# A change to a kernel

A Trainium2 kernel in raw Bass. Each change is traced through the code before it is run; then its result is given, and at the end why.

## The inputs

From the reference program:

~~~python
kernel_name = 'mk_vit_tower_d1_tok_img1024_r4_f1b3a9'
~~~

The reference program's inputs, by name, type and shape:

~~~text
x: float32 [32, 3, 96, 96]
L0_tok_W: float32 [256, 768]
L0_tok_b: float32 [256]
L0_tok_class_token: float32 [1, 1, 256]
L0_tok_pos_embedding: float32 [1, 37, 256]
L0_attn_ln1_w: float32 [256]
L0_attn_ln1_b: float32 [256]
L0_attn_q_w: float32 [256, 256]
L0_attn_q_b: float32 [256]
L0_attn_k_w: float32 [256, 256]
L0_attn_k_b: float32 [256]
L0_attn_v_w: float32 [256, 256]
L0_attn_v_b: float32 [256]
L0_attn_o_w: float32 [256, 256]
L0_attn_o_b: float32 [256]
L0_attn_ln2_w: float32 [256]
L0_attn_ln2_b: float32 [256]
L0_attn_fc_w: float32 [1024, 256]
L0_attn_fc_b: float32 [1024]
L0_attn_proj_w: float32 [256, 1024]
L0_attn_proj_b: float32 [256]
L0_ffn_gate_w: float32 [16, 256]
L0_ffn_Wg: float32 [16, 1024, 256]
L0_ffn_Wu: float32 [16, 1024, 256]
L0_ffn_Wd: float32 [16, 256, 1024]
L0_ffn_Sg: float32 [512, 256]
L0_ffn_Su: float32 [512, 256]
L0_ffn_Sd: float32 [256, 512]
~~~

## The kernel

This version passes the check below. Parts that the changes do not touch are left out, as marked.

~~~python
from contextlib import ExitStack
import numpy as np
import concourse.bass as bass
from concourse import mybir
P = 128
IMAGES, GRID, PATCH_K = 32, 36, 768
SEQ = GRID + 1
T = IMAGES * SEQ
TILES = -(-T // P)
TP = TILES * P
D = 256
KC = D // P
TKC = PATCH_K // P
H, HD = 16, 16
HH = H // 2
MLP = 1024
MC = MLP // P
# ... lines 18 to 21 left out
SH = 512
SC = SH // P
ROW = D + E
BASE = SEQ + 2
# ... lines 26 to 28 left out
ROUNDS = BITS // RBITS
NOWHERE = 4096.0
PAIRS = MC // 2
WGU = 2 * KC * MLP
WEX = WGU + MC * D
# ... lines 34 to 41 stand in the diff
B_QKV, B_O, B_PROJ, BIASES = 0, 3 * D, 4 * D, 5 * D
PARTS = (0, 32, 64)
BP = PARTS[-1] + 1
K_ID, K_TRI = 0, P
# ... lines 46 to 50 left out
K_STEP = K_SAME + P
KCOLS = K_STEP + ROUNDS
F32 = mybir.dt.float32
BF16 = mybir.dt.bfloat16
F16 = mybir.dt.float16
I32 = mybir.dt.int32
U32 = mybir.dt.uint32
# ... lines 58 to 60 left out
class Step:
    def __init__(self, i, c):
        self.i, self.c, self.par = i, c, c % 2
    @property
    def n(self):
        return self.i * 2 + self.c
    @property
    def half(self):
        return self.i + self.c // 2
    def off(self, k):
        return Step(self.i, self.c + k)
    def times(self, per, plus):
        return self.i * (2 * per) + (self.c * per + plus)
def vit_tower(nc, patches, sel, wtok, base, wqkv, bias, wo, wfc, wproj, cols, gate,
              wsh, wsd, wex, consts, out):
    with ExitStack() as ctx:
        def sb(name, shape, dt=F32):
            return ctx.enter_context(nc.sbuf_tensor(name, shape, dt))
        def sem(name):
            return ctx.enter_context(nc.semaphore(name))
        bank = [ctx.enter_context(nc.psum_tensor(f"bank{n}", [P, 512], F32)) for n in range(8)]
# ... lines 82 to 87 left out
        def ps_tok(t):
            return bank[7 if t % 2 and t < TILES - 1 else 0]
# ... lines 90 to 94 left out
        rows = nc.dram_tensor("token_rows", (TP, ROW), F32).ap()
        parts = nc.dram_tensor("bias_parts", (len(PARTS), BIASES), BF16).ap()
        kst = sb("kst", [P, KCOLS])
        ident = kst[:, K_ID:K_ID + P]
        colc = sb("colc", [P, COLS])
        nhalf = sb("nhalf", [P, 1])
        tri_b = sb("tri_b", [P, P], BF16)
        ones_b = sb("ones_b", [P, P], BF16)
        wtok_s = sb("wtok_s", [P, TKC, D])
        base_s = sb("base_s", [BASE, D])
# ... lines 105 to 107 left out
        bias_s = sb("bias_s", [BP, BIASES], BF16)
        wo_s = sb("wo_s", [P, KC, D])
        wfc_s = sb("wfc_s", [P, KC, MLP])
        wproj_s = sb("wproj_s", [P, MC, D])
        gate_s = sb("gate_s", [P, KC, E])
        wsh_s = sb("wsh_s", [P, KC, 2 * SH])
# ... lines 114 to 120 stand in the diff
        total, less, spread = sb("total", [P, 3, TILES]), sb("less", [P, 3, TILES]), sb("spread", [P, 3, TILES])
        beside = sb("beside", [P, D])
        tmp = sb("tmp", [P, 6])
        rstd = sb("rstd", [P, 4])
        shift = sb("shift", [P, 3])
# ... lines 126 to 130 left out
        x2_16 = [sb(f"x2_16{b}", [P, KC, P], F16) for b in range(2)]
# ... lines 132 to 138 left out
        hsh_s = sb("hsh_s", [P, TP])
# ... lines 140 to 145 left out
        yT = sb("yT", [P, KC, TP])
# ... lines 147 to 168 left out
        warm = sb("warm", [1, 2])
        slot = sb("slot", [HC, E, 2], U32)
        gel_sh = sb("gel_sh", [P, 512])
        flat3 = lambda t: t[:].rearrange("p k n -> p (k n)")
        hshT = [flat3(wtok_s)[:, 0:TP], flat3(wqkv_s)[:, 0:TP], wex_s[1][:, WGU:WGU + TP], hsh_s[:]]
# ... lines 174 to 179 stand in the diff
            if par == 0:
                return as16((wfc_s, wproj_s)[part])[:, piece * n16:(piece + 1) * n16]
            if part == 0:
                return as16(wsh_s)[:, piece * n16:(piece + 1) * n16]
            if piece < 6:
                return as16(wtok_s)[:, piece * n16:(piece + 1) * n16]
            return as16(wqkv_s)[:, (piece - 6) * n16:(piece - 5) * n16]
        slot_g = [sb(f"slot_g{b}_{k}", [HR, 1], U32) for b in range(2) for k in range(2)]
        slot_s = [sb(f"slot_s{b}_{k}", [HR, 1], U32) for b in range(2) for k in range(2)]
        assert T + 2 * (HR - HC) <= TP
        weight = [sb(f"weight{b}_{k}", [HC, 1]) for b in range(2) for k in range(2)]
        xg = [sb(f"xg{b}_{k}", [HR, ROW]) for b in range(2) for k in range(2)]
        taken = 0
        def part(n):
            nonlocal taken
            taken += n
            assert taken <= SCRATCH
            return scratch[:, taken - n:taken]
        xgT = [part(KC * C).rearrange("p (k c) -> p k c", k=KC) for _ in range(2)]
        x16 = [[part(KC * C // 2).bitcast(F16).rearrange("p (k c) -> p k c", k=KC) for _ in range(2)] for _ in range(2)]
        gel = [part(2 * C) for _ in range(2)]
        hexT = part(MC * C).rearrange("p (m c) -> p m c", m=MC)
        eoT = part(KC * C).rearrange("p (k c) -> p k c", k=KC)
        eo_all = part(4 * D)[0:HR]
# ... lines 204 to 209 stand in the diff
        score_out = sem("score_out")
        init_out = sem("init_out")
        spare_made, eo_cleared = sem("spare_made"), sem("eo_cleared")
        ones_made, casts_made, bias_made = sem("ones_made"), sem("casts_made"), sem("bias_made")
        bias_out, bias_in = sem("bias_out"), sem("bias_in")
        tok_done, h_copied = sem("tok_done"), sem("h_copied")
        a_stats, a_shift, a_rstd, x0_made, xh_made = sem("a_stats"), sem("a_shift"), sem("a_rstd"), sem("x0_made"), sem("xh_made")
        xh_turned, xnT_made = sem("xh_turned"), sem("xnT_made")
# ... lines 218 to 229 left out
        v_passed, a_passed, p_passed = sem("v_passed"), sem("a_passed"), sem("p_passed")
# ... lines 231 to 252 left out
        width = lambda lo: min(SPAN, T - lo)
        rows_of = lambda t: min(P, T - t * P)
        SHARED = [(lo, m) for lo in range(0, TP, SPAN) for m in range(SC)]
# ... lines 256 to 261 left out
        HIDE = {r: [j for j in range(EARLY, len(SHARED)) if done_by(r - 1) < 4 * (j - EARLY + 1) <= done_by(r) or
                    (r == 1 and 4 * (j - EARLY + 1) <= done_by(0))] if r else [] for r in range(ROUNDS)}
        assert sum(len(h) for h in HIDE.values()) == len(SHARED) - EARLY
# ... lines 265 to 279 stand in the diff
            def load_gu(s, e):
                sp.dma_start(wex_s[s.par][:, 0:WGU], wex[e, :, 0:WGU]).then_inc(gu_in[s.par], 16)
            def load_dn(s, e):
                sp.dma_start(wex_s[s.par][:, WGU:WEX], wex[e, :, WGU:WEX]).then_inc(dn_in[s.par], 16)
            def store_y(s):
# ... lines 285 to 298 stand in the diff
            sp.dma_start(wsd_s[:], wsd).then_inc(w_in["moe"], 16)
# ... lines 300 to 305 stand in the diff
            sp.wait_ge(scores_made, 1)
            sp.dma_start(rows[:, D:ROW].rearrange("(t p) e -> p t e", p=P), score[:]).then_inc(score_out, 16)
            sp.wait_ge(sd_done, TILES)
            load_dn(Step(0, 1), 1)
            for t in range(0, TILES, 2):
                sp.wait_ge(init_made, t + 2)
                sp.dma_start(out[t * P:(t + 2) * P, :].rearrange("(t p) d -> p t d", p=P), h_all[:, t:t + 2, :]).then_inc(init_out, 16)
            def next_gu(s):
                sp.wait_ge(wlo_made, s.times(HALVES, -HALVES))
                load_gu(s, s.n)
            def next_dn(s):
                sp.wait_ge(down_done, s.times(1, -1))
                load_dn(s, s.n)
            next_gu(Step(0, 2))
            with sp.Fori(0, E // 2 - 2) as i:
                for u in (2, 3):
                    next_gu(Step(i, u + 1))
                    next_dn(Step(i, u))
            next_gu(Step(0, E - 1))
            next_dn(Step(0, E - 2))
# ... lines 326 to 336 stand in the diff
                gp.sem_inc(p_passed, 1)
                gp.tensor_scalar(tmp[:, k:k + 1], squares, 1 / D, EPS, ALU.mult, ALU.add).then_inc(p_chain, 1)
                gp.wait_ge(p_chain, base_count(1))
                return gp.tensor_tensor(rstd[:, k:k + 1], tmp[:, k:k + 1], nhalf[:], ALU.pow)
            def shift_of(k, t, at):
                gp.wait_ge(p_chain, at(2))
                return gp.tensor_tensor(shift[:, k:k + 1], rstd[:, k:k + 1], less[:, k, t:t + 1], ALU.mult)
            def norm_c(s, at):
                gp.wait_ge(c_stats, s.times(1, 1))
                gp.wait_ge(x2_made, s.times(1, 0))
                inverse_root(1, spread[:, 1, s.n:s.n + 1], at).then_inc(p_chain, 1)
                shift_of(1, s.n, at).then_inc(c_rstd, 1)
            def norm_a(s, at):
                gp.wait_ge(a_stats, s.times(1, 1))
                gp.wait_ge(xh_made, s.times(1, 0))
                inverse_root(0, spread[:, 0, s.n:s.n + 1], at).then_inc(p_chain, 1)
                shift_of(0, s.n, at).then_inc(a_shift, 1)
                gp.tensor_tensor(tmp[:, 4:5], rstd[:, 0:1], rstd[:, 0:1], ALU.mult).then_inc(p_chain, 1)
                gp.wait_ge(p_chain, at(3))
                gp.tensor_tensor(tmp[:, 5:6], tmp[:, 4:5], spread[:, 0, s.n:s.n + 1], ALU.mult).then_inc(p_chain, 1)
                gp.wait_ge(p_chain, at(4))
                inverse_root(3, tmp[:, 5:6], lambda k: at(4 + k)).then_inc(a_rstd, 1)
            def norm_f(s, at):
                gp.wait_ge(f_stats, s.times(1, 1))
                gp.wait_ge(y_made, s.times(1, 0))
                inverse_root(2, spread[:, 2, s.n:s.n + 1], at).then_inc(p_chain, 1)
                shift_of(2, s.n, at).then_inc(f_rstd, 1)
            def rest_of_fc(b):
                lo, hi = b * nfc // 2, (b + 1) * nfc // 2
                gp.wait_ge(fchi_made, b + 1)
                gp.tensor_tensor(wfc16[1][:, lo:hi], wfc_raw[:, lo:hi], wfc16[0][:, lo:hi], ALU.subtract).then_inc(fclo_made, 1)
            def rest_of_x2(s):
                gp.wait_ge(x2hi_made, s.times(1, 1))
                gp.tensor_tensor(x2_16[1][:], x2T[:], x2_16[0][:], ALU.subtract).then_inc(x2lo_made, 1)
            def sum_hx(s):
                gp.wait_ge(x1_made, s.times(1, 1))
                gp.wait_ge(h2_made, s.times(1, 0))
                gp.tensor_tensor(hx[:], h_all[:, s.n, :], x_all[:, s.n, :], ALU.add).then_inc(hx_made, 1)
            count = 0
            def after(n):
                nonlocal count
# ... lines 378 to 384 stand in the diff
                if t + 2 < TILES:
                    norm_a(s.off(2), after(5))
                if t == 0:
# ... lines 388 to 398 stand in the diff
            sum_hx(Step(0, TILES - 1))
            norm_f(Step(0, TILES - 2), after(2))
            norm_f(Step(0, TILES - 1), after(2))
# ... lines 402 to 411 left out
            def scatter(s, k):
# ... lines 413 to 417 left out
                gp.indirect_dma_start(out, bass.IndirectOffsetOnAxis(slot_s[b][:], 0), eo[b], None,
                                      compute_op=ALU.add).then_inc(scattered, 16)
# ... lines 420 to 441 left out
        def _(act):
            def load_exp():
                act.activation(warm[:, 1:2], warm[:, 0:1], ACT.Exp)
# ... lines 445 to 453 stand in the diff
            def squares(k, t, src, done):
                nonlocal means
                means += 1
                act.sem_inc(a_passed, 1)
                act.activation(less[:, k, t:t + 1], total[:, k, t:t + 1], ACT.Copy, scale=-1 / D).then_inc(mean_made, 1)
                act.wait_ge(mean_made, means)
                act.sem_inc(a_passed, 1)
                act.activation(beside[:], src, ACT.Square, bias=less[:, k, t:t + 1],
# ... lines 462 to 468 stand in the diff
                act.wait_ge(o_done, s.times(1, 1))
                act.activation(x_all[:, s.n, :], ps_o[:, 0:D], ACT.Copy, accum_out=total[:, 1, s.n:s.n + 1]).then_inc(x1_made, 1)
            def squares_c(s):
                act.wait_ge(x1_made, s.times(1, 1))
                squares(1, s.n, x_all[:, s.n, :], c_stats)
            def squares_f(s):
                act.wait_ge(h2_made, s.times(1, 1))
                squares(2, s.n, h_all[:, s.n, :], f_stats)
            def norm(dst, src, k, done):
                act.sem_inc(a_passed, 1)
                act.activation(dst, src, ACT.Identity, scale=rstd[:, k:k + 1], bias=shift[:, k:k + 1]).then_inc(done, 1)
            def norm_a(s):
                act.wait_ge(a_shift, s.times(1, 1))
                norm(x_all[:, s.n, :], h_all[:, s.n, :], 0, x0_made)
# ... lines 483 to 485 left out
            def norm_f(s, has_older=True):
                act.wait_ge(f_rstd, s.times(1, 1))
                if has_older:
                    act.wait_ge(y_out[s.par], s.half * 16)
                norm(y_s[s.par][:], h_all[:, s.n, :], 2, y_made)
            def scale_xh(s):
                act.wait_ge(a_rstd, s.times(1, 1))
                act.wait_ge(x0_made, s.times(1, 1))
                act.sem_inc(a_passed, 1)
                act.activation(xh[s.par][:], x_all[:, s.n, :], ACT.Copy, scale=rstd[:, 3:4]).then_inc(xh_made, 1)
            def affine(dst, src, col, w, b):
                for k in range(KC):
                    last = act.activation(dst[:, k, :], src[:, k * P:(k + 1) * P], ACT.Identity,
                                          scale=col[:, w + k:w + k + 1], bias=col[:, b + k:b + k + 1])
                return last
            def halve_fc():
                act.wait_ge(w_in["fc"], 16)
                for b in range(2):
                    lo, hi = b * nfc // 2, (b + 1) * nfc // 2
                    act.activation(wfc16[0][:, lo:hi], wfc_raw[:, lo:hi], ACT.Copy, scale=SPLIT)
                    act.activation(wfc_raw[:, lo:hi], wfc_raw[:, lo:hi], ACT.Copy, scale=SPLIT).then_inc(fchi_made, 1)
            def turn_xn(s):
                act.wait_ge(xh_turned, s.times(1, 1))
                affine(xnT, ps_xn, colc, COL_LN1W, COL_LN1B).then_inc(xnT_made, 1)
            def negate_qk(s):
                act.wait_ge(qk_done, s.times(1, 1))
                act.wait_ge(qk_made, s.times(1, 0))
                act.activation(neg[:], ps_qk[:], ACT.Relu, scale=-1.0).then_inc(neg_made, 1)
            def exp_qk(s):
                act.wait_ge(neg_made, s.times(1, 1))
                act.activation(expo[:], neg[:], ACT.Exp, scale=-1.0).then_inc(exp_made, 1)
            def copy_v(s):
                act.wait_ge(v_done, s.times(1, 1))
                act.activation(vx[s.par][:].rearrange("p j e -> p (j e)"), ps_v[:, 0:D], ACT.Copy).then_inc(v_made, 1)
            def turn_attn(s):
                act.wait_ge(num_done, s.times(2, 2))
                act.activation(attnT[:].rearrange("p k t -> p (k t)"), ps_at, ACT.Copy).then_inc(attnT_made, 1)
            def turn_x2(s):
# ... lines 524 to 526 left out
                act.activation(x2_16[0][:], x2T[:], ACT.Copy).then_inc(x2hi_made, 1)
            def gelu(s, groups=(0, 1)):
                for g in groups:
                    act.wait_ge(fc_done, s.times(2, g + 1))
                    for k in range(4):
                        m = 4 * g + k
                        last = act.activation(hidT[:, m, :], ps_fc[g][:, k * P:(k + 1) * P], ACT.Gelu, scale=1 / (SPLIT * XSPLIT),
                                              bias=colc[:, COL_FCB + m:COL_FCB + m + 1])
                    last.then_inc(hid_made, 1)
            def turn_y(s):
# ... lines 537 to 552 stand in the diff
            turn_xn(Step(0, 1))
            copy_h(Step(0, 3))
            def gelu_shared(j):
                act.wait_ge(sgu_done, j + 1)
# ... lines 557 to 561 left out
            def turn(t, soon=(), late_on=()):
# ... lines 563 to 567 left out
                if t + 1 < TILES:
                    copy_v(s.off(1))
# ... lines 570 to 590 left out
                if t + 2 < TILES:
                    norm_a(s.off(2))
# ... lines 593 to 631 left out
            for b in range(len(ps_scoreT)):
                act.wait_ge(score_turned, b + 1)
                lo = b * 512
                n = min(512, T - lo)
                act.activation(scoreT[:, lo:lo + n], ps_scoreT[b][:, 0:n], ACT.Copy).then_inc(scoreT_made, 1)
            def split_w(s, pieces):
                for n in pieces:
                    if n == 0:
                        act.wait_ge(gu_in[s.par], s.half * 16 + 16)
                        act.sem_inc(a_passed, 1)
                    act.activation(w16(s.par, 0, n), wex_s[s.par][:, n * n16:(n + 1) * n16], ACT.Copy, scale=SPLIT).then_inc(whi_made, 1)
# ... lines 643 to 647 left out
            def turn_x(s):
                act.wait_ge(x_turned, s.times(1, 1))
                act.activation(xgT[s.par].rearrange("p k c -> p (k c)"), ps_xt[:, 0:KC * C],
                               ACT.Copy, scale=SPLIT).then_inc(xgT_made, 1)
                act.activation(x16[s.par][0].rearrange("p k c -> p (k c)"), ps_xt[:, 0:KC * C],
                               ACT.Copy, scale=SPLIT).then_inc(xhi_made, 1)
            def gelu_e(s, p):
                act.wait_ge(egu_done, s.times(PAIRS, p + 1))
                act.activation(gel[p % 2], ps_gate[p % 2][:, 0:2 * C], ACT.Gelu,
                               scale=1 / SPLIT ** 2).then_inc(egel_made, 1)
            def copy_eoT(s):
                act.wait_ge(down_done, s.times(1, 1))
                for k in range(KC):
                    last = act.activation(eoT[:, k, :], ps_down[k][:, 0:C], ACT.Copy)
# ... lines 662 to 675 left out
            with act.Fori(0, E // 2 - 1) as i:
                expert(Step(i, 1), False, False)
                expert(Step(i, 2), False, False)
            expert(Step(0, E - 1), False, True)
# ... lines 680 to 685 stand in the diff
            for n in range(len(PARTS)):
                ve.tensor_copy(bpart[:, n, :], src[:]).then_inc(bias_made, 1)
                step += 1
                if n < len(PARTS) - 1:
                    ve.wait_ge(bias_made, step)
                    ve.tensor_tensor(brest[:], src[:], bpart[:, n, :], ALU.subtract).then_inc(bias_made, 1)
# ... lines 692 to 698 stand in the diff
            def heads(ap, g):
                return ap.rearrange("p (h d) -> p h d", d=HD)[:, g * HH:(g + 1) * HH]
            def qk_product(s, g, dst):
                q = heads(qk[s.par][:, 0:D], g).unsqueeze(2).to_broadcast([P, HH, H, HD])
                k = qk[s.par][:, D:2 * D].rearrange("p (j d) -> p j d", d=HD).unsqueeze(1).to_broadcast([P, HH, H, HD])
                ve.tensor_tensor(dst.rearrange("p (h j d) -> p h j d", h=HH, j=H), q, k, ALU.mult).then_inc(v_chain, 1)
            def qk_sum(s, g, src, at):
                ve.wait_ge(v_chain, at)
                ve.tensor_reduce(qkt[:, g * HH:(g + 1) * HH, :], src.rearrange("p (h j d) -> p h j d", h=HH, j=H),
                                 AX, ALU.add).then_inc(v_chain, 1)
            def normalise(s, at):
                ve.wait_ge(v_chain, at)
                ve.tensor_tensor(qkt[:], qkt[:], rden[:].unsqueeze(2).to_broadcast([P, H, H]), ALU.mult).then_inc(v_chain, 1)
            def v_product(s, g, dst, at):
# ... lines 713 to 716 left out
                ve.tensor_tensor(dst.rearrange("p (j h e) -> p j h e", j=H, h=HH), a, v, ALU.mult).then_inc(prod_made, 1)
            def add_mlp(s):
                ve.wait_ge(proj_done, s.times(1, 1))
                ve.wait_ge(hx_made, s.times(1, 1))
                ve.scalar_tensor_tensor(h_all[:, s.n, :], ps_proj[:, 0:D], 1.0, hx[:], ALU.mult, ALU.add,
                                        accum_out=total[:, 2, s.n:s.n + 1]).then_inc(h2_made, 1)
            def combine(s):
                ve.wait_ge(exp_made, s.times(1, 1))
                ve.scalar_tensor_tensor(qk[s.par][:], ps_qk[:], 0.0, expo[:], ALU.max, ALU.add).then_inc(qk_made, 1)
            combine(Step(0, 0))
            def shared_hidden(j):
                lo, m = SHARED[j]
                ve.wait_ge(sgel_made, j + 1)
                n = width(lo)
                ve.tensor_tensor(hshT[m][:, lo:lo + n], ps_shared(j)[:, SPAN:SPAN + n],
                                 gel_sh[:, (j % 2) * SPAN:(j % 2) * SPAN + n], ALU.mult).then_inc(shid_made, 1)
            chain = 0
            def after(n):
                nonlocal chain
                chain += n
                base = chain - n
                return lambda k: base + k
            def turn(t):
# ... lines 740 to 755 left out
                ve.tensor_reduce(den[:], qkt[:], AX, ALU.add).then_inc(v_chain, 1)
# ... lines 757 to 785 left out
            ve.tensor_tensor(score[:], lg, mx[:].unsqueeze(2).to_broadcast([P, TILES, E]), ALU.subtract).then_inc(centred, 1)
# ... lines 787 to 789 left out
            for lo in range(0, TILES, 4):
                hi = min(lo + 4, TILES)
                by = [P, hi - lo, WAYS, E]
                ve.tensor_tensor(ways[:, lo:hi], score[:, lo:hi].unsqueeze(2).to_broadcast(by),
                                 sums[:, lo:hi].unsqueeze(2).unsqueeze(3).to_broadcast(by), ALU.mult).then_inc(ways_made, 1)
# ... lines 795 to 800 left out
            def split_w(s, pieces):
                for n in pieces:
                    ve.wait_ge(whi_made, s.times(HALVES, n + 1))
                    ve.sem_inc(v_passed, 1)
                    ve.scalar_tensor_tensor(w16(s.par, 1, n), wex_s[s.par][:, n * n16:(n + 1) * n16], SPLIT, w16(s.par, 0, n),
                                            ALU.mult, ALU.subtract).then_inc(wlo_made, 1)
            def split_x(s):
                ve.wait_ge(xhi_made, s.times(1, 1))
                ve.tensor_tensor(x16[s.par][1], xgT[s.par], x16[s.par][0], ALU.subtract).then_inc(xlo_made, 1)
            def shared_out(t):
                ve.wait_ge(sd_done, (t | 1) + 1)
                n = rows_of(t)
                ve.tensor_tensor(h_all[0:n, t, :], ps_sd[t % 8][0:n], h_all[0:n, t, :], ALU.add).then_inc(init_made, 1)
# ... lines 814 to 891 left out
            def hidden(s, p):
                ve.wait_ge(egel_made, s.times(PAIRS, p + 1))
                ve.scalar_tensor_tensor(hexT[:, 2 * p:2 * p + 2, :].rearrange("p m c -> p (m c)"), ps_up[p % 2][:, 0:2 * C],
                                        1 / SPLIT ** 2, gel[p % 2], ALU.mult, ALU.mult).then_inc(ehid_made, 1)
            def take_weight(s):
                if not (isinstance(s.n, int) and s.n < 2):
                    ve.wait_ge(eo_made, s.times(2, -2))
                ve.wait_ge(row_in[s.par], s.half * 32 + 32)
                for k in range(2):
                    ve.tensor_copy(weight[2 * s.par + k][:], xg[2 * s.par + k][0:HC, bass.ds(s.n + D, 1)]).then_inc(weight_made, 1)
            def weigh(s):
# ... lines 903 to 908 left out
                for k in range(2):
                    ve.tensor_scalar(eo[2 * s.par + k][0:HC], ps_ot[0:HC, k * D:(k + 1) * D],
                                     weight[2 * s.par + k][:], None, ALU.mult).then_inc(eo_made, 1)
# ... lines 912 to 938 left out
        def _(pe):
            def turn_two(dst, src, done):
                for k in range(KC):
                    last = pe.transpose(dst[:, k * P:(k + 1) * P], src[:, k * P:(k + 1) * P], ident)
                last.then_inc(done, 1)
            def add_bias(dst, lo, n):
# ... lines 945 to 957 stand in the diff
                    pe.wait_ge(v_made, s.times(1, 0))
                turn_two(ps_xn, xh[s.par], xh_turned)
            def project_qk(s):
                if not (isinstance(s.n, int) and s.n == 0):
                    pe.wait_ge(qk_made, s.times(1, 0))
                add_bias(ps_qk, B_QKV, 2 * D)
                for k in range(KC):
                    last = pe.matmul(ps_qk[:], xnT[:, k, :], wqkv_s[:, k, 0:2 * D], start=False, stop=(k == KC - 1))
                last.then_inc(qk_done, 1)
            def project_v(s):
                pe.wait_ge(xnT_made, s.times(1, 1))
# ... lines 969 to 972 left out
            def project_attn(s):
# ... lines 974 to 979 left out
                pe.matmul(ps_o[:, 0:D], ident, x_all[:, s.n, :], start=False, stop=False)
# ... lines 981 to 987 left out
            def mlp(s):
                pe.wait_ge(x2hi_made, s.times(1, 1))
                products = [(k, 0, 0) for k in range(KC)] + [(k, 1, 0) for k in range(KC)] + [(k, 0, 1) for k in range(KC)]
                for m in range(MC):
                    for n, (k, a, b) in enumerate(products):
                        if m == 0 and n == 2 * KC:
                            pe.wait_ge(x2lo_made, s.times(1, 1))
                        last = pe.matmul(ps_fc[m // 4][:, (m % 4) * P:(m % 4 + 1) * P],
                                         wfc16[a][:, k * MLP + m * P:k * MLP + (m + 1) * P], x2_16[b][:, k, :],
                                         start=(n == 0), stop=(n == len(products) - 1))
# ... lines 998 to 1011 left out
            def sum_values(s, groups=(0, 1)):
                if s.n >= 2:
                    pe.wait_ge(x2T_made, s.n if s.n == TILES - 1 else s.n - 1)
                for g in groups:
                    pe.wait_ge(prod_made, s.times(2, g + 1))
                    for j in range(H):
                        last = pe.matmul(ps_at[:, g * P:(g + 1) * P], (prod[s.par], late)[g][:, j * P:(j + 1) * P], ident,
                                         is_transpose=True, start=(j == 0), stop=(j == H - 1))
                    last.then_inc(num_done, 1)
            def shared_gate_up(j):
                lo, m = SHARED[j]
# ... lines 1023 to 1028 left out
                for x in range(2):
                    for k in range(KC):
                        last = pe.matmul(ps_shared(j)[:, x * SPAN:x * SPAN + width(lo)],
                                         wsh_s[:, k, x * SH + m * P:x * SH + (m + 1) * P], yT[:, k, lo:lo + width(lo)],
# ... lines 1033 to 1041 left out
            def early(*blocks):
                for j in blocks:
                    for _ in shared_gate_up(j):
                        pass
            def keep_busy(n):
                for _ in range(n):
# ... lines 1048 to 1064 stand in the diff
            def turn(t, soon=(), late_on=()):
                s = Step(0, t)
                if t >= 1:
                    sum_values(s.off(-1), (0,))
# ... lines 1069 to 1077 left out
                if t + 1 < TILES:
                    project_qk(s.off(1))
# ... lines 1080 to 1085 left out
                for n in soon:
                    embed(n)
                if t >= 3:
                    turn_y(s.off(-3))
                for n in late_on:
                    embed(n)
            turn(0, (4,), (5, 6))
            pe.wait_ge(w_in["o"], 16)
            turn(1, (7,), (8,))
            pe.wait_ge(fclo_made, 2)
            pe.wait_ge(w_in["proj"], 16)
            turn(2, (), (9,))
            turn(3)
            pe.wait_ge(w_in["moe"], 48)
            pe.wait_ge(h_copied, TILES)
# ... lines 1101 to 1156 left out
            pe.transpose(ps_count[:, P:P + E], cand[0:E].bitcast(F32).to_broadcast([E, P]), ident[0:E, 0:E]).then_inc(cut_turned, 1)
# ... lines 1158 to 1188 left out
            def turn_x(s):
                pe.wait_ge(row_in[s.par], s.half * 32 + 32)
# ... lines 1191 to 1198 left out
            def gate_up(s, p):
# ... lines 1200 to 1204 left out
                for w, dst in ((0, ps_gate), (KC, ps_up)):
                    for x in range(2):
                        m = 2 * p + x
                        products = [(k, a, b) for k in range(KC) for a, b in ((0, 0), (0, 1), (1, 0))]
                        for n, (k, a, b) in enumerate(products):
                            piece, lo = divmod((w + k) * MLP + m * P, n16)
# ... lines 1211 to 1213 left out
            def down(s, p):
                if p == 0:
                    pe.wait_ge(dn_in[s.par], s.half * 16 + 16)
                pe.wait_ge(ehid_made, s.times(PAIRS, p + 1))
                for m in (2 * p, 2 * p + 1):
                    for k in range(KC):
                        lo = WGU + m * D + k * P
# ... lines 1221 to 1262 left out
def _lay_out(inp):
    f = {k: np.asarray(v) for k, v in inp.items()}
    def chunks(w):
        return np.ascontiguousarray(w.T.reshape(-1, P, w.shape[0]).transpose(1, 0, 2))
    x = f["x"].reshape(IMAGES, 3, 6, 16, 6, 16).transpose(0, 2, 4, 1, 3, 5).reshape(IMAGES, GRID, PATCH_K)
    tok = np.zeros((TP, PATCH_K), x.dtype)
    tok[:T].reshape(IMAGES, SEQ, PATCH_K)[:, 1:] = x
    a = {"patches": np.ascontiguousarray(tok.reshape(TILES, P, TKC, P).transpose(0, 3, 2, 1))}
    sel = np.zeros((BASE, TP), np.float32)
# ... lines 1272 to 1278 stand in the diff
    bs = [f["L0_attn_%s_b" % n] for n in "qkv"]
    a["wqkv"] = chunks(np.concatenate(ws))
    a["bias"] = np.concatenate(bs + [f["L0_attn_o_b"], f["L0_attn_proj_b"]]).reshape(P, -1)
    a["wo"] = chunks(f["L0_attn_o_w"])
    a["wfc"] = chunks(f["L0_attn_fc_w"])
    a["wproj"] = chunks(f["L0_attn_proj_w"])
    two = lambda v: v.reshape(-1, P).T
    a["cols"] = np.concatenate([two(f["L0_attn_" + n]) for n in ("ln1_w", "ln1_b", "ln2_w", "ln2_b", "fc_b")], axis=1)
    a["gate"] = chunks(f["L0_ffn_gate_w"])
    a["wsh"] = chunks(np.concatenate([f["L0_ffn_Sg"], f["L0_ffn_Su"]]))
    a["wsd"] = chunks(f["L0_ffn_Sd"])
    def expert_chunks(w):
        e, o, k = w.shape
        return w.transpose(0, 2, 1).reshape(e, k // P, P, o).transpose(0, 2, 1, 3).reshape(e, P, -1)
    a["wex"] = np.concatenate([expert_chunks(f["L0_ffn_" + n]) for n in ("Wg", "Wu", "Wd")], axis=2)
    c = np.zeros((P, KCOLS), np.float32)
    c[:, K_ID:K_ID + P] = np.eye(P)
    c[:, K_TRI:K_TRI + P] = np.triu(np.ones((P, P)), 1)
    tt = np.repeat(np.arange(TILES), E)
    c[:, K_CHUNK:K_CHUNK + TILES * E] = tt
    c[:, K_PART:K_PART + TILES * E] = np.arange(P)[:, None]
    c[:, K_LIM:K_LIM + TILES * E] = np.where(tt * P + np.arange(P)[:, None] < T, 2.0, -1.0)
    c[:, K_IOTA:K_IOTA + HC] = np.arange(HC)
    row = np.arange(P)
    c[:, K_SAME:K_SAME + P] = row[:, None] % E == row[None] % E
    bits = BITS - RBITS * (np.arange(ROUNDS) + 1)
    c[:, K_STEP:] = (row[:, None] // E << bits[None]).astype(np.int32).view(np.float32)
    a["consts"] = c
    return {k: np.ascontiguousarray(v) for k, v in a.items()}
_ORDER = ["patches", "sel", "wtok", "base", "wqkv", "bias", "wo", "wfc", "wproj", "cols", "gate",
          "wsh", "wsd", "wex", "consts"]
def kernel(**inputs):
    import concourse.bacc as _bacc
    from concourse.bass_utils import run_bass_kernel_spmd as _run
    laid = _lay_out(inputs)
    nc = _bacc.Bacc("TRN2", target_bir_lowering=False, num_devices=1)
    args = [nc.dram_tensor(f"in_{n}", laid[n].shape, mybir.dt.from_np(laid[n].dtype), kind="ExternalInput").ap()
            for n in _ORDER]
    args.append(nc.dram_tensor("out_rows", (TP, D), F32, kind="ExternalOutput").ap())
    vit_tower(nc, *args)
    r = _run(nc, [{f"in_{n}": laid[n] for n in _ORDER}], core_ids=[0])
    return r.results[0]["out_rows"][:T].reshape(IMAGES, SEQ, D)
~~~

## The check

Each version is built for the chip and then run in the instruction-level simulator with its race detector on. The run must end, and the outputs must be finite and agree with the reference within bounds. A version can fail by a data race, a semaphore race, a deadlock, NaN or inf, wrong values, a read of memory that it has not written, or a refusal by the build. The simulator fills memory that was never written with NaN and refuses most reads of bytes that still belong to an earlier tile.

## Change 1, to the kernel above

~~~diff
--- before.py
+++ after.py
@@ -34,8 +34,11 @@
 SCRATCH = max(H * D, (2 * KC + 4 + MC + KC + 2 * KC) * C + 4 * D)
 EPS = 1e-5
 WARM = 14
+CHUNK = TKC // 3
 SPLIT = 256.0
 XSPLIT = 64.0
+PSPLIT = 16.0
+SPLIT_TILES = range(2, 5)
 HALVES = 8
 COL_LN1W, COL_LN1B, COL_LN2W, COL_LN2B, COL_FCB = 0, 2, 4, 6, 8
 COLS = 16
@@ -114,7 +117,6 @@
         wsd_s = sb("wsd_s", [P, SC, D])
         wex_s = [sb(f"wex_s{b}", [P, WEX]) for b in range(2)]
         patch_s = [sb(f"patch_s{b}", [P, TKC, P]) for b in range(2)]
-        sel_s = [sb(f"sel_s{b}", [BASE, P]) for b in range(2)]
         h_all = sb("h_all", [P, TILES, D])
         x_all = sb("x_all", [P, TILES, D])
         hx = sb("hx", [P, D])
@@ -174,6 +176,26 @@
         as16 = lambda t: flat3(t).bitcast(F16)
         n16 = WGU // HALVES
         nfc = KC * MLP
+        ntok, npatch = TKC * D, TKC * P
+        raw_patch = {t: wex_s[0][:, nfc + i * npatch:nfc + (i + 1) * npatch].rearrange("p (k n) -> p k n", k=TKC)
+                     for i, t in enumerate(SPLIT_TILES)}
+        taken1 = KC * 2 * SH
+        def place1(n):
+            nonlocal taken1
+            taken1 += n
+            assert taken1 <= WEX
+            return wex_s[1][:, taken1 - n:taken1]
+        wtok16 = [place1(ntok // 2).bitcast(F16).rearrange("p (k n) -> p k n", k=TKC) for _ in range(2)]
+        patch16 = {t: [place1(npatch // 2).bitcast(F16).rearrange("p (k n) -> p k n", k=TKC) for _ in range(2)]
+                   for t in list(SPLIT_TILES)[2:]}
+        for i, t in enumerate(list(SPLIT_TILES)[:2]):
+            lo = nfc + (len(SPLIT_TILES) + i) * npatch
+            patch16[t] = [wex_s[0][:, lo + b * npatch // 2:lo + (b + 1) * npatch // 2].bitcast(F16)
+                          .rearrange("p (k n) -> p k n", k=TKC) for b in range(2)]
+        sel16 = place1(TP // 2)[0:3 * BASE].bitcast(BF16)
+        base16 = place1(D // 2)[0:3 * BASE].bitcast(BF16)
+        base_rest = place1(D)[0:BASE]
+        base_part = place1(3 * D // 2)[0:BASE].bitcast(BF16).rearrange("p (q n) -> p q n", q=3)
         wfc_raw = wex_s[0][:, 0:nfc]
         wfc16 = [as16(wfc_s)[:, b * nfc:(b + 1) * nfc] for b in range(2)]
         def w16(par, part, piece):
@@ -204,6 +226,12 @@
         eo = [eo_all[:, n * D:(n + 1) * D] for n in range(4)]
         w_in = {n: sem(f"in_{n}") for n in ("bias", "consts", "tok", "qkv", "o", "fc", "proj", "moe")}
         patch_in = [sem(f"patch_in{b}") for b in range(2)]
+        first_in = [sem(f"first_in{c}") for c in range(4)]
+        late_in = [sem(f"late_in{b}") for b in range(2)]
+        raw_in = {t: sem(f"raw_in{t}") for t in SPLIT_TILES}
+        base_made, base_in, marks_in = sem("base_made"), sem("base_in"), [sem(f"marks_in{b}") for b in range(2)]
+        tokhi_made, toklo_made, phi_made, plo_made = sem("tokhi_made"), sem("toklo_made"), sem("phi_made"), sem("plo_made")
+        rest_in, var_made, root_made = sem("rest_in"), sem("var_made"), sem("root_made")
         gu_in = [sem(f"gu_in{b}") for b in range(2)]
         dn_in = [sem(f"dn_in{b}") for b in range(2)]
         y_out = [sem(f"y_out{b}") for b in range(2)]
@@ -265,15 +293,25 @@
         @block.sync
         def _(sp):
             def load_patch(s):
-                sp.dma_start(patch_s[s.par][:], patches[s.n]).then_inc(patch_in[s.par], 16)
-                sp.dma_start(sel_s[s.par][:], sel[s.n]).then_inc(patch_in[s.par], 16)
-            sp.dma_start(wtok_s[:], wtok).then_inc(w_in["tok"], 16)
-            load_patch(Step(0, 0))
+                sp.dma_start(patch_s[s.par][:], patches[s.n]).then_inc(late_in[s.par], 16)
+            third = lambda c: slice(c * CHUNK, (c + 1) * CHUNK)
+            half = TKC // 2
+            marks = sel.bitcast(BF16)
             sp.dma_start(base_s[:], base).then_inc(w_in["tok"], 16)
+            sp.dma_start(wtok_s[:, third(0), :], wtok[:, third(0), :]).then_inc(first_in[0], 16)
+            sp.dma_start(patch_s[0][:, third(1), :], patches[0, :, third(1), :]).then_inc(first_in[1], 16)
+            sp.dma_start(wtok_s[:, third(2), :], wtok[:, third(2), :]).then_inc(first_in[2], 16)
+            sp.dma_start(sel16[:, 0:2 * P], marks[:, 0:2 * P]).then_inc(marks_in[0], 16)
+            sp.dma_start(patch_s[1][:, 0:half, :], patches[1, :, 0:half, :]).then_inc(patch_in[1], 16)
+            sp.wait_ge(base_made, 5)
+            for q in range(1, 3):
+                sp.dma_start(base16[q * BASE:(q + 1) * BASE, :], base_part[:, q, :]).then_inc(base_in, 16)
             sp.wait_ge(bias_made, 5)
             sp.dma_start(parts.rearrange("n (p j) -> p n j", p=P), bpart[:]).then_inc(bias_out, 16)
-            load_patch(Step(0, 1))
-            sp.wait_ge(ones_made, 1)
+            sp.dma_start(raw_patch[2], patches[2]).then_inc(raw_in[2], 16)
+            sp.dma_start(sel16[:, 2 * P:TP], marks[:, 2 * P:TP]).then_inc(marks_in[1], 16)
+            sp.dma_start(kst[:, K_TRI:KCOLS], consts[:, K_TRI:KCOLS]).then_inc(rest_in, 16)
+            sp.wait_ge(ones_made, 2)
             sp.wait_ge(bias_out, 16)
             for n, q in enumerate(PARTS):
                 sp.dma_start(bias_s[q:q + 1, :], parts[n:n + 1, :]).then_inc(bias_in, 16)
@@ -285,14 +323,14 @@
                 sp.wait_ge(y_made, s.times(1, 1))
                 sp.dma_start(rows[bass.ds(s.n * P, P), 0:D], y_s[s.par][:]).then_inc(y_out[s.par], 16)
             def next_patch(s):
-                sp.wait_ge(tok_done, s.times(1, -1))
+                sp.wait_ge(tok_done, s.n - 1 if s.n >= 7 else 1 + s.par)
                 load_patch(s)
-            next_patch(Step(0, 2))
+            next_patch(Step(0, 6))
             sp.dma_start(wo_s[:], wo).then_inc(w_in["o"], 16)
-            next_patch(Step(0, 3))
+            next_patch(Step(0, 5))
             sp.dma_start(wfc_raw, wfc.rearrange("p k n -> p (k n)")).then_inc(w_in["fc"], 16)
             sp.dma_start(wproj_s[:], wproj).then_inc(w_in["proj"], 16)
-            for t in range(4, TILES):
+            for t in range(7, TILES):
                 next_patch(Step(0, t))
             sp.dma_start(gate_s[:], gate).then_inc(w_in["moe"], 16)
             sp.dma_start(wsh_s[:], wsh).then_inc(w_in["moe"], 16)
@@ -300,6 +338,7 @@
             sp.wait_ge(fclo_made, 2)
             load_gu(Step(0, 0), 0)
             load_dn(Step(0, 0), 0)
+            sp.wait_ge(tok_done, TILES)
             load_gu(Step(0, 1), 1)
             for t in range(TILES):
                 store_y(Step(0, t))
@@ -326,11 +365,11 @@
             next_dn(Step(0, E - 1))
         @block.gpsimd
         def _(gp):
-            gp.memset(bias_s[:], 0.0)
+            gp.memset(warm[:], 0.0)
+            gp.memset(ones_b[:], 1.0).then_inc(ones_made, 1)
             gp.memset(nhalf[:], -0.5)
-            gp.memset(ones_b[:], 1.0)
-            gp.memset(warm[:], 0.0).then_inc(ones_made, 1)
-            gp.wait_ge(ones_made, 1)
+            gp.memset(bias_s[:], 0.0).then_inc(ones_made, 1)
+            gp.wait_ge(ones_made, 2)
             for n, idx in enumerate(slot_g + slot_s):
                 gp.iota(idx[:], [[0, 1]], base=T - HC + (n % 2) * (HR - HC), channel_multiplier=1).then_inc(spare_made, 1)
             def inverse_root(k, squares, base_count):
@@ -378,7 +417,10 @@
                 count += n
                 base = count - n
                 return lambda k: base + k
-            norm_a(Step(0, 0), after(5))
+            gp.wait_ge(var_made, 1)
+            gp.tensor_tensor(rstd[:, 0:1], tmp[:, 0:1], nhalf[:], ALU.pow).then_inc(root_made, 1)
+            gp.wait_ge(var_made, 2)
+            gp.tensor_tensor(rstd[:, 3:4], tmp[:, 5:6], nhalf[:], ALU.pow).then_inc(a_rstd, 1)
             norm_a(Step(0, 1), after(5))
             for t in range(TILES + 1):
                 s = Step(0, t)
@@ -388,11 +430,10 @@
                     rest_of_fc(0)
                     rest_of_fc(1)
                 if t >= 2:
+                    rest_of_x2(s.off(-2))
                     sum_hx(s.off(-2))
                 if t >= 3:
                     norm_f(s.off(-3), after(2))
-                if t >= 2:
-                    rest_of_x2(s.off(-2))
                 if t >= 1:
                     norm_c(s.off(-1), after(2))
             rest_of_x2(Step(0, TILES - 1))
@@ -445,9 +486,16 @@
             def load_gelu():
                 act.activation(warm[:, 1:2], warm[:, 0:1], ACT.Gelu)
             act.dma_start(braw[:], bias).then_inc(w_in["bias"], 16)
-            act.dma_start(kst[:], consts).then_inc(w_in["consts"], 16)
+            for c in range(3):
+                dst, src = (wtok_s, wtok) if c == 1 else (patch_s[0], patches[0])
+                act.dma_start(dst[:, c * CHUNK:(c + 1) * CHUNK, :], src[:, c * CHUNK:(c + 1) * CHUNK, :])\
+                   .then_inc(patch_in[0] if c == 2 else first_in[c], 16)
+            act.dma_start(patch_s[1][:, TKC // 2:, :], patches[1, :, TKC // 2:, :]).then_inc(first_in[3], 16)
+            act.dma_start(ident, consts[:, K_ID:K_TRI]).then_inc(w_in["consts"], 16)
             act.dma_start(colc[:], cols).then_inc(w_in["consts"], 16)
             act.dma_start(wqkv_s[:], wqkv).then_inc(w_in["qkv"], 16)
+            for t in (3, 4):
+                act.dma_start(raw_patch[t], patches[t]).then_inc(raw_in[t], 16)
             act.wait_ge(ones_made, 1)
             load_exp()
             means = 0
@@ -462,7 +510,9 @@
                                accum_out=spread[:, k, t:t + 1]).then_inc(done, 1)
             def copy_h(s):
                 act.wait_ge(tok_done, s.times(1, 1))
-                act.activation(h_all[:, s.n, :], ps_tok(s.n)[:, 0:D], ACT.Copy, accum_out=total[:, 0, s.n:s.n + 1]).then_inc(h_copied, 1)
+                act.activation(h_all[:, s.n, :], ps_tok(s.n)[:, 0:D], ACT.Copy,
+                               scale=1 / (SPLIT * PSPLIT) if s.n in SPLIT_TILES else 1.0,
+                               accum_out=total[:, 0, s.n:s.n + 1]).then_inc(h_copied, 1)
                 act.wait_ge(h_copied, s.times(1, 1))
                 squares(0, s.n, h_all[:, s.n, :], a_stats)
             def copy_x1(s):
@@ -537,16 +587,28 @@
                 act.wait_ge(y_turned, s.times(1, 1))
                 act.activation(yT[:, :, bass.ds(s.n * P, P)], ps_y.rearrange("p (k t) -> p k t", k=KC),
                                ACT.Copy).then_inc(yT_made, 1)
+            def halve_tok():
+                for c in range(3):
+                    act.wait_ge(first_in[c], 16 if c == 2 else 32)
+                    part = slice(c * CHUNK, (c + 1) * CHUNK)
+                    act.activation(wtok16[0][:, part, :], wtok_s[:, part, :], ACT.Copy, scale=SPLIT).then_inc(tokhi_made, 1)
+            def halve_patch(t):
+                act.wait_ge(raw_in[t], 16)
+                act.activation(patch16[t][0], raw_patch[t], ACT.Copy, scale=PSPLIT).then_inc(phi_made, 1)
+            halve_tok()
             act.wait_ge(w_in["consts"], 32)
             act.activation(col2[:], colc[:, COL_LN2W:COL_LN2W + 2 * KC], ACT.Copy, scale=XSPLIT).then_inc(col2_made, 1)
             copy_h(Step(0, 0))
+            halve_patch(2)
             norm_a(Step(0, 0))
             scale_xh(Step(0, 0))
+            turn_xn(Step(0, 0))
             copy_h(Step(0, 1))
-            turn_xn(Step(0, 0))
-            copy_v(Step(0, 0))
+            halve_patch(3)
+            halve_patch(4)
             negate_qk(Step(0, 0))
             exp_qk(Step(0, 0))
+            copy_v(Step(0, 0))
             norm_a(Step(0, 1))
             scale_xh(Step(0, 1))
             copy_h(Step(0, 2))
@@ -680,6 +742,17 @@
             copy_eoT(Step(0, E - 1))
         @block.vector
         def _(ve):
+            ve.wait_ge(w_in["tok"], 16)
+            hi = base16[0:BASE]
+            ve.tensor_copy(hi, base_s[:]).then_inc(base_made, 1)
+            ve.wait_ge(base_made, 1)
+            ve.tensor_tensor(base_rest, base_s[:], hi, ALU.subtract).then_inc(base_made, 1)
+            ve.wait_ge(base_made, 2)
+            ve.tensor_copy(base_part[:, 1, :], base_rest).then_inc(base_made, 1)
+            ve.wait_ge(base_made, 3)
+            ve.tensor_tensor(base_rest, base_rest, base_part[:, 1, :], ALU.subtract).then_inc(base_made, 1)
+            ve.wait_ge(base_made, 4)
+            ve.tensor_copy(base_part[:, 2, :], base_rest).then_inc(base_made, 1)
             ve.wait_ge(w_in["bias"], 16)
             step = 0
             src = braw
@@ -692,7 +765,30 @@
                     step += 1
                     ve.wait_ge(bias_made, step)
                 src = brest
-            ve.wait_ge(w_in["consts"], 32)
+            def rest_of_tok():
+                for c in range(3):
+                    ve.wait_ge(tokhi_made, c + 1)
+                    part = slice(c * CHUNK, (c + 1) * CHUNK)
+                    ve.scalar_tensor_tensor(wtok16[1][:, part, :], wtok_s[:, part, :], SPLIT, wtok16[0][:, part, :],
+                                            ALU.mult, ALU.subtract).then_inc(toklo_made, 1)
+            def rest_of_patch(t):
+                ve.wait_ge(phi_made, t - 1)
+                ve.scalar_tensor_tensor(patch16[t][1], raw_patch[t], PSPLIT, patch16[t][0], ALU.mult, ALU.subtract).then_inc(plo_made, 1)
+            def first_shift():
+                one = lambda a, n: a[:, n:n + 1]
+                squares = spread[:, 0, 0:1]
+                ve.wait_ge(a_stats, 1)
+                ve.tensor_scalar(one(tmp, 0), squares, 1 / D, EPS, ALU.mult, ALU.add).then_inc(var_made, 1)
+                ve.wait_ge(root_made, 1)
+                ve.scalar_tensor_tensor(one(tmp, 4), one(rstd, 0), one(rstd, 0), squares, ALU.mult, ALU.mult).then_inc(v_passed, 1)
+                ve.tensor_tensor(one(shift, 0), one(rstd, 0), less[:, 0, 0:1], ALU.mult).then_inc(a_shift, 1)
+                ve.wait_ge(v_passed, 1)
+                ve.tensor_scalar(one(tmp, 5), one(tmp, 4), 1 / D, EPS, ALU.mult, ALU.add).then_inc(var_made, 1)
+            rest_of_tok()
+            first_shift()
+            for t in SPLIT_TILES:
+                rest_of_patch(t)
+            ve.wait_ge(rest_in, 16)
             ve.tensor_copy(iota_b[:], kst[:, K_IOTA:K_IOTA + HC]).then_inc(v_passed, 1)
             ve.tensor_copy(same_b[:], kst[:, K_SAME:K_SAME + P]).then_inc(v_passed, 1)
             ve.tensor_copy(tri_b[:], kst[:, K_TRI:K_TRI + P]).then_inc(casts_made, 1)
@@ -945,13 +1041,35 @@
                 pe.matmul(dst[:, 0:n], ones_b[0:BP, :], bias_s[:, lo:lo + n], start=True, stop=False)
             def embed(t):
                 s = Step(0, t)
-                pe.wait_ge(patch_in[s.par], s.half * 32 + 32)
-                if t >= 2:
+                if t == 1:
+                    pe.wait_ge(patch_in[1], 16)
+                    pe.wait_ge(first_in[3], 16)
+                else:
                     pe.wait_ge(h_copied, t - 1 if t < TILES - 1 else t)
-                pe.matmul(ps_tok(t)[:, 0:D], sel_s[s.par][:], base_s[:], start=True, stop=False)
+                if t == 2:
+                    pe.wait_ge(marks_in[1], 16)
+                    pe.wait_ge(toklo_made, 3)
+                pe.matmul(ps_tok(t)[:, 0:D], sel16[:, t * P:(t + 1) * P], base16, start=True, stop=False)
+                if t in SPLIT_TILES:
+                    pe.wait_ge(plo_made, t - 1)
+                    products = [(patch16[t][b][:, k, :], wtok16[a][:, k, :]) for b, a in ((0, 0), (0, 1), (1, 0)) for k in range(TKC)]
+                else:
+                    if t >= 5:
+                        pe.wait_ge(late_in[s.par], 16 * ((t - 3) // 2))
+                    products = [(patch_s[s.par][:, k, :], wtok_s[:, k, :]) for k in range(TKC)]
+                for n, (x, w) in enumerate(products):
+                    last = pe.matmul(ps_tok(t)[:, 0:D], x, w, start=False, stop=(n == len(products) - 1))
+                last.then_inc(tok_done, 1)
+            def embed_first():
                 for k in range(TKC):
-                    last = pe.matmul(ps_tok(t)[:, 0:D], patch_s[s.par][:, k, :], wtok_s[:, k, :], start=False, stop=(k == TKC - 1))
-                last.then_inc(tok_done, 1)
+                    if k % CHUNK == 0:
+                        pe.wait_ge(first_in[k // CHUNK], 16 if k // CHUNK == 2 else 32)
+                    if k == 2 * CHUNK:
+                        pe.wait_ge(patch_in[0], 16)
+                    pe.matmul(ps_tok(0)[:, 0:D], patch_s[0][:, k, :], wtok_s[:, k, :], start=(k == 0), stop=False)
+                pe.wait_ge(base_in, 32)
+                pe.wait_ge(marks_in[0], 16)
+                pe.matmul(ps_tok(0)[:, 0:D], sel16[:, 0:P], base16, start=False, stop=True).then_inc(tok_done, 1)
             def turn_xh(s):
                 pe.wait_ge(xh_made, s.times(1, 1))
                 if not (isinstance(s.n, int) and s.n == 0):
@@ -1048,17 +1166,16 @@
                     pe.matmul(ps_tr[:], ones_b[:], ones_b[:].unsqueeze(1).to_broadcast([P, 4, P]), start=True, stop=True)
             pe.wait_ge(ones_made, 1)
             keep_busy(WARM)
-            pe.wait_ge(w_in["tok"], 32)
-            embed(0)
+            embed_first()
             embed(1)
             pe.wait_ge(w_in["consts"], 32)
-            keep_busy(4)
             turn_xh(Step(0, 0))
-            keep_busy(4)
+            keep_busy(3)
             pe.wait_ge(bias_in, 16 * len(PARTS))
             pe.wait_ge(w_in["qkv"], 16)
+            pe.wait_ge(xnT_made, 1)
+            project_qk(Step(0, 0))
             project_v(Step(0, 0))
-            project_qk(Step(0, 0))
             embed(2)
             turn_xh(Step(0, 1))
             embed(3)
@@ -1272,7 +1389,9 @@
     t = np.arange(T)
     sel[t % SEQ, t] = 1
     sel[np.where(t % SEQ == 0, SEQ + 1, SEQ), t] = 1
-    a["sel"] = np.ascontiguousarray(sel.reshape(BASE, TILES, P).transpose(1, 0, 2))
+    in_halves = np.isin(np.arange(TP) // P, SPLIT_TILES)
+    marks = np.where(sel > 0, np.where(in_halves, SPLIT * PSPLIT, 1.0), 0.0).astype(np.float32)
+    a["sel"] = np.tile(np.ascontiguousarray((marks.view(np.uint32) >> 16).astype(np.uint16)).view(np.float32), (3, 1))
     a["wtok"] = chunks(f["L0_tok_W"])
     a["base"] = np.concatenate([f["L0_tok_pos_embedding"][0], f["L0_tok_b"][None], f["L0_tok_class_token"][0]])
     ws = [f["L0_attn_%s_w" % n] for n in "qkv"]
~~~

### Trace

1. The diff in order.
   - Constants `CHUNK`=2, `PSPLIT`=16 and tiles 2 to 4 as `SPLIT_TILES`; `sel_s` removed.
   - New views in `wex_s[0]` and `wex_s[1]`: `raw_patch`, `wtok16`, `patch16`, `sel16`, `base16`, `base_rest`, `base_part`.
   - Twenty new semaphores.
   - sync: loads split in thirds, base parts moved by DMA, `late_in`, loads from tile 5, a `tok_done` wait before `load_gu(Step(0, 1), 1)`.
   - gpsimd: memset order, tile 0's roots, `rest_of_x2` moved earlier.
   - scalar: loads, halving, the scale in `copy_h`, start order.
   - vector: base split, low halves, `first_shift`, `rest_in`.
   - tensor: `embed`, `embed_first`, start order.
   - host: `sel` as packed bf16.

2. Do the views fit and stay apart? WEX = 4096+2048 = 6144 and nfc = 2048. In `wex_s[0]`, raw patches take 2048..4352, `patch16[2]` 4352..5120 and `patch16[3]` 5120..5888. `wfc_raw` is 0..2048. In `wex_s[1]`, `wtok16` takes 2048..3584, `patch16[4]` ..4352, `sel16` ..4992, `base16` ..5120, `base_rest` ..5376 and `base_part` ..5760. All are inside 6144 and disjoint. Three times BASE is 117 partitions, below 128. `sel_s` is gone, so space shrinks.

3. Are these bytes overwritten too early? `load_gu(Step(0, 0), 0)` and its dn load hit raw and split patches in `wex_s[0]`. The sync queue has by then passed `next_patch` for tile 9, which waits `tok_done` 8, so embeds 2 to 4 are finished. Their `plo_made` waits cover the scalar and vector reads of the raw data. `load_gu(Step(0, 1), 1)` hits `wtok16`; it now follows `sp.wait_ge(tok_done, TILES)`. `hshT[2]` occupies 4096..5376 of `wex_s[1]`, over `sel16` and `base16`. The tensor queue waits `h_copied, TILES` before the printed point after turn 3, so the shared products, and the vector writes that follow `sgel_made`, come after every embed.

4. First loads. `first_in[0]` gets wtok third 0 and patch third 0, 32 in all; `first_in[1]` gets patch third 1 and wtok third 1, 32; `first_in[2]` gets wtok third 2, 16; `patch_in[0]` gets patch third 2, 16. `embed_first` waits 32, 32, 16 and 16. `halve_tok` waits 32, 32, 16. Tile 1 waits both halves, `patch_in[1]` and `first_in[3]`. No wait accepts a partial sum, so two DMAs on one semaphore do no harm.

5. Later loads. The sync order is tiles 6, 5, 7, 8, 9. Tile 6 waits `tok_done` 1, when `patch_s[0]` is free; tile 5 waits 2. Tile 7 waits 6, after embed 5; tiles 8 and 9 wait 7 and 8. The `late_in` waits for t=5..9 are 16, 16, 32, 32, 48. Slot 1 carries tiles 5, 7, 9 and slot 0 carries 6, 8, so the values match and one load per slot semaphore is in flight.

6. Base and marks. The vector engine makes five `base_made` increments, each dependency waited. Sync waits 5, then copies parts 1 and 2 to partitions 39.. and 78... The tensor engine waits `base_in` 32, which carries the order of the direct write of part 0 too. `marks_in[0]` covers tiles 0 and 1, `marks_in[1]` the rest. Is the bf16 exact? Marks are 1.0 and 4096.0, whose low 16 bits are zero. Three bf16 parts rebuild the fp32 base closely.

7. Values of split tiles. Patch times 16 and wtok times 256 give 4096, the same as the marks. `copy_h` scales by 1/4096 before the accumulator output. The dropped low-by-low product is near 2^-22. Patches stay far inside fp16 range at a factor of 16. Tile 0's accumulation begins with `start=(k == 0)` and ends with the marks product; the Trainium skill's PSUM page has the first matmul clear the bank's bits and the rest add, which fits one group in bank 0.

8. Tile 0's norm. Vector makes var; gpsimd pow gives `rstd[0]` with `root_made`; vector forms rstd² times spread into `tmp[4]`, waits `v_passed` 1, forms `tmp[5]`. No printed earlier instruction increments `v_passed`. The original inverse_root applied 1/D and EPS to the same product, so values agree. Does gpsimd's `norm_a(Step(0, 1))` overwrite inputs early? It waits `xh_made` 1, which follows `a_shift`, `a_rstd` and both scalar norms. `a_shift` now has two producers, but the second increment follows `xh_made` 1 and so the first wait. `p_chain` counts from 0 in both code and waits, because tile 0's `after(5)` is gone.

9. Memsets. `ones_made` 1 now rides on `ones_b`, with `warm` one instruction before it on the same engine. The scalar engine reads `warm` after 1. The skill's GPSIMD page warns that cores do not barrier each other. Here core 0 owns partition 0 of both memsets and does its shares in turn, and `ones_b` completes only when all cores do. The warm result itself is unused. `bias_s` is covered by value 2.

10. Start order. Tensor: embed_first, embed 1, turn_xh 0, then `xnT_made` 1, qk, v, embed 2. Scalar: copy_h 0, halve 2, norm, scale, turn_xn 0, copy_h 1, halves 3 and 4, negate, exp, copy_v 0. `raw_in[2]` depends only on `bias_made` 5, made before vector reaches `rest_of_tok`. Vector waits phi 1..3 and none depends on qk. Embed 2 needs plo 1 and `h_copied` 1. `turn_xh(Step(0, 1))` needs `v_made` 1, which scalar reaches after `qk_done`. No cycle forms. Sync's new wait for `tok_done` 10 precedes `store_y`; embed 9 sits in turn 2, and y buffers are reused only from tile 2's norm_f, a later stage.

11. Constants. Vector now waits `rest_in`, not consts; the ident part stays under 32. Later vector work follows `exp_made`, from a scalar queue that already waited consts 32.

12. The moved `rest_of_x2(s.off(-2))` needs `x2hi_made` t-1, fed by norm_c of the previous trip. Could it block norm_f(t-3) while scalar waits for that before turn_x2(t-2)? The order inside scalar `turn` is left out, so this stays unresolved. The placement skips the low 2048 columns of `wex_s[1]`.

13. Forecast: the riskiest new access is `load_gu` and `hshT[2]` over the `wex_s` scratch, closed by `sp.wait_ge(tok_done, TILES)` and `pe.wait_ge(h_copied, TILES)`. The residual risk is the gpsimd reordering. The printed lines point to a pass.

Verdict before the run: it passes the check (chance of passing: 77 in 100).

### Result

The version passed the check. It also gave the right result on a Trainium2 chip.

## Why change 1 passed

A near version failed with a semaphore race:

~~~text
SemaphoreRace: PE (I-2861) waits for semaphore $109 patch_in1 >= 16, which can be met by SP (I-57) (incremented it to 16) and also by SP (I-58) (incremented it to 32): on hardware the wait may pass after either.
~~~

From that version to this one (the hunks that bear on the fault; 6 others are left out):

~~~diff
--- before.py
+++ after.py
@@ -229,6 +228,7 @@
         patch_in = [sem(f"patch_in{b}") for b in range(2)]
         first_in = [sem(f"first_in{c}") for c in range(4)]
+        late_in = [sem(f"late_in{b}") for b in range(2)]
         raw_in = {t: sem(f"raw_in{t}") for t in SPLIT_TILES}
-        base_made, base_in, marks_in = sem("base_made"), sem("base_in"), sem("marks_in")
+        base_made, base_in, marks_in = sem("base_made"), sem("base_in"), [sem(f"marks_in{b}") for b in range(2)]
         tokhi_made, toklo_made, phi_made, plo_made = sem("tokhi_made"), sem("toklo_made"), sem("phi_made"), sem("plo_made")
         rest_in, var_made, root_made = sem("rest_in"), sem("var_made"), sem("root_made")
@@ -294,21 +294,21 @@
         def _(sp):
             def load_patch(s):
-                sp.dma_start(patch_s[s.par][:], patches[s.n]).then_inc(patch_in[s.par], 16)
+                sp.dma_start(patch_s[s.par][:], patches[s.n]).then_inc(late_in[s.par], 16)
             third = lambda c: slice(c * CHUNK, (c + 1) * CHUNK)
             half = TKC // 2
+            marks = sel.bitcast(BF16)
+            sp.dma_start(base_s[:], base).then_inc(w_in["tok"], 16)
             sp.dma_start(wtok_s[:, third(0), :], wtok[:, third(0), :]).then_inc(first_in[0], 16)
             sp.dma_start(patch_s[0][:, third(1), :], patches[0, :, third(1), :]).then_inc(first_in[1], 16)
             sp.dma_start(wtok_s[:, third(2), :], wtok[:, third(2), :]).then_inc(first_in[2], 16)
-            sp.dma_start(base_s[:], base).then_inc(w_in["tok"], 16)
-            sp.dma_start(sel_s[0][:], sel[0]).then_inc(patch_in[0], 16)
+            sp.dma_start(sel16[:, 0:2 * P], marks[:, 0:2 * P]).then_inc(marks_in[0], 16)
             sp.dma_start(patch_s[1][:, 0:half, :], patches[1, :, 0:half, :]).then_inc(patch_in[1], 16)
-            sp.dma_start(sel_s[1][:], sel[1]).then_inc(patch_in[1], 16)
-            sp.dma_start(raw_patch[2], patches[2]).then_inc(raw_in[2], 16)
+            sp.wait_ge(base_made, 5)
+            for q in range(1, 3):
+                sp.dma_start(base16[q * BASE:(q + 1) * BASE, :], base_part[:, q, :]).then_inc(base_in, 16)
             sp.wait_ge(bias_made, 5)
             sp.dma_start(parts.rearrange("n (p j) -> p n j", p=P), bpart[:]).then_inc(bias_out, 16)
-            sp.wait_ge(base_made, 5)
-            for q in range(3):
-                sp.dma_start(base16[q * BASE:(q + 1) * BASE, :], base_part[:, q, :]).then_inc(base_in, 16)
-            sp.dma_start(sel16, marks.bitcast(BF16)).then_inc(marks_in, 16)
+            sp.dma_start(raw_patch[2], patches[2]).then_inc(raw_in[2], 16)
+            sp.dma_start(sel16[:, 2 * P:TP], marks[:, 2 * P:TP]).then_inc(marks_in[1], 16)
             sp.dma_start(kst[:, K_TRI:KCOLS], consts[:, K_TRI:KCOLS]).then_inc(rest_in, 16)
             sp.wait_ge(ones_made, 2)
@@ -1044,12 +1045,10 @@
                     pe.wait_ge(patch_in[1], 16)
                     pe.wait_ge(first_in[3], 16)
-                    pe.matmul(ps_tok(t)[:, 0:D], sel_s[1][:], base_s[:], start=True, stop=False)
                 else:
                     pe.wait_ge(h_copied, t - 1 if t < TILES - 1 else t)
-                    if t == 2:
-                        pe.wait_ge(base_in, 48)
-                        pe.wait_ge(marks_in, 16)
-                        pe.wait_ge(toklo_made, 3)
-                    pe.matmul(ps_tok(t)[:, 0:D], sel16[:, t * P:(t + 1) * P], base16, start=True, stop=False)
+                if t == 2:
+                    pe.wait_ge(marks_in[1], 16)
+                    pe.wait_ge(toklo_made, 3)
+                pe.matmul(ps_tok(t)[:, 0:D], sel16[:, t * P:(t + 1) * P], base16, start=True, stop=False)
                 if t in SPLIT_TILES:
                     pe.wait_ge(plo_made, t - 1)
@@ -1057,5 +1056,5 @@
                 else:
                     if t >= 5:
-                        pe.wait_ge(patch_in[s.par], 16 * ((t - 3) // 2 + s.par))
+                        pe.wait_ge(late_in[s.par], 16 * ((t - 3) // 2))
                     products = [(patch_s[s.par][:, k, :], wtok_s[:, k, :]) for k in range(TKC)]
                 for n, (x, w) in enumerate(products):
@@ -1067,8 +1066,9 @@
                         pe.wait_ge(first_in[k // CHUNK], 16 if k // CHUNK == 2 else 32)
                     if k == 2 * CHUNK:
-                        pe.wait_ge(patch_in[0], 32)
+                        pe.wait_ge(patch_in[0], 16)
                     pe.matmul(ps_tok(0)[:, 0:D], patch_s[0][:, k, :], wtok_s[:, k, :], start=(k == 0), stop=False)
-                pe.wait_ge(w_in["tok"], 16)
-                pe.matmul(ps_tok(0)[:, 0:D], sel_s[0][:], base_s[:], start=False, stop=True).then_inc(tok_done, 1)
+                pe.wait_ge(base_in, 32)
+                pe.wait_ge(marks_in[0], 16)
+                pe.matmul(ps_tok(0)[:, 0:D], sel16[:, 0:P], base16, start=False, stop=True).then_inc(tok_done, 1)
             def turn_xh(s):
                 pe.wait_ge(xh_made, s.times(1, 1))
~~~

The change is most exposed where DMAs share a counting semaphore. In the near version, `patch_in[1]` received both the half load of `patch_s[1]` and the load of `sel_s[1]`, 32 in all. Tile 1 waited `pe.wait_ge(patch_in[1], 16)`. The message names that semaphore and value; I-57 and I-58 are likely these two loads. The rule comes from the message: a wait may not be reachable through an increment that it does not count and that is ordered neither after the wait nor after the increments it counts. The DMA page agrees, since early engine completions of a second DMA can fill the count.

Here the marks load goes to `marks_in[0]`, so `patch_in[1]` has one increment of 16. The `first_in[0]` and `first_in[1]` pairs are waited at their full 32.

The near version also sent later patches to `patch_in`. Its tile 5 wait came to 32 and its tile 6 wait to 16, while the totals after those loads would be 48 each, so both were short (from the code, not run). Now `.then_inc(late_in[s.par], 16)` starts from zero and `16 * ((t - 3) // 2)` gives 16, 16, 32, 32, 48 for tiles 5 to 9. Each refill waits `tok_done` until the slot's previous reader has finished.

The reused scratch in `wex_s[1]` is held by `sp.wait_ge(tok_done, TILES)` before `load_gu(Step(0, 1), 1)` and, under `hshT[2]`, by `pe.wait_ge(h_copied, TILES)`; `load_gu(Step(0, 0), 0)` and its dn load into `wex_s[0]` follow the `tok_done` wait of 8 for tile 9.

The trace in hindsight. The forecast was right. Steps 4 and 5 decided it by counting each DMA semaphore against its waits. Step 10 is false in "`raw_in[2]` depends only on `bias_made` 5": the sync queue also passes `sp.wait_ge(base_made, 5)` first. Vector makes both before `rest_of_tok`, so no cycle follows. Step 3's list for `hshT[2]`, 4096..5376, omits the tail of `patch16[4]` and `base_rest`; the waits it cites cover the former, and the latter's last read precedes them. Step 12 rested on left-out scalar `turn` lines. The pass settles its deadlock doubt for the simulator run, and the chip run also ended with the right result.

To carry over. When a start-up load is split or its companion moved to another DMA, recount for every semaphore which DMAs feed it and check that each wait equals the full sum, leaving out only increments that are ordered after the wait or after the increments it counts. Give later refills their own count, or include the start-up increments in their waits.
